# A change to a kernel

A Trainium2 kernel in Tile. Each change is traced through the code before it is run; then its result is given, and at the end why.

## The inputs

From the reference program:

~~~python
kernel_name = 'mk_gnn_ffn_d4_gnn_r32_202eb6'
~~~

The reference program's inputs, by name, type and shape:

~~~text
x: float32 [3125, 256]
src: int32 [50000]
dst: int32 [50000]
L0_gnn_W: float32 [256, 256]
L0_gnn_att_src: float32 [4, 64]
L0_gnn_att_dst: float32 [4, 64]
L0_gnn_bias: float32 [256]
L0_ffn_router_w: float32 [8, 256]
L0_ffn_w1: float32 [8, 256, 256]
L0_ffn_b1: float32 [8, 256]
L0_ffn_w2: float32 [8, 256, 256]
L0_ffn_b2: float32 [8, 256]
L1_gnn_W1: float32 [256, 256]
L1_gnn_a1_src: float32 [4, 64]
L1_gnn_a1_dst: float32 [4, 64]
L1_gnn_W2: float32 [256, 256]
L1_gnn_a2_src: float32 [1, 256]
L1_gnn_a2_dst: float32 [1, 256]
L1_ffn_U_i: float32 [256, 256]
L1_ffn_V_i: float32 [256, 256]
L1_ffn_b_i: float32 [256]
L1_ffn_U_f: float32 [256, 256]
L1_ffn_V_f: float32 [256, 256]
L1_ffn_b_f: float32 [256]
L1_ffn_U_c: float32 [256, 256]
L1_ffn_V_c: float32 [256, 256]
L1_ffn_b_c: float32 [256]
L1_ffn_U_o: float32 [256, 256]
L1_ffn_V_o: float32 [256, 256]
L1_ffn_b_o: float32 [256]
L2_gnn_W1: float32 [256, 256]
L2_gnn_b1: float32 [256]
L2_gnn_W2: float32 [256, 256]
L2_gnn_b2: float32 [256]
L2_gnn_W3: float32 [256, 256]
L2_gnn_b3: float32 [256]
L2_ffn_Wr: float32 [256, 8]
L2_ffn_br: float32 [8]
L2_ffn_ln_g: float32 [8, 256]
L2_ffn_ln_b: float32 [8, 256]
L2_ffn_W1: float32 [8, 256, 1024]
L2_ffn_b1: float32 [8, 1024]
L2_ffn_W2: float32 [8, 1024, 256]
L2_ffn_b2: float32 [8, 256]
L3_gnn_W: float32 [256, 256]
L3_ffn_Wg: float32 [256, 8]
L3_ffn_bg: float32 [8]
L3_ffn_W1: float32 [8, 256, 512]
L3_ffn_b1: float32 [8, 512]
L3_ffn_W2: float32 [8, 512, 256]
L3_ffn_b2: float32 [8, 256]
~~~

## The kernel

This version passes the check below. Parts that the changes do not touch are left out, as marked.

~~~python
from contextlib import ExitStack
import concourse.bass as bass
import concourse.tile as tile
from concourse import mybir
from concourse.ap import dram_disjoint_views
from concourse._compat import with_exitstack
from concourse.masks import make_identity
F32 = mybir.dt.float32
I32 = mybir.dt.int32
BF16 = mybir.dt.bfloat16
FP16 = mybir.dt.float16
AF = mybir.ActivationFunctionType
ALU = mybir.AluOpType
AX = mybir.AxisListType
PSUM = bass.MemoryType.PSUM
DRAM = bass.MemoryType.DRAM
P = 128
N = 3125
NT = 25
NP = NT * P
LAST = N - (NT - 1) * P
D = 256
KD = D // P
NH, HC = 4, 64
E = 8
EP, ET = 125, 400
DUMP = NP * NP
GRP = 5
WIN, HALF = 16, 100
CAP, RUN, PICK = 384, 32, 25
# ... lines 31 to 37 stand in the diff
EACH = NP + P
FOUR = 4
SLOTS = (2 * N + E * (P - 1)) // P
# ... lines 41 to 46 stand in the diff
NEG = -1.0e30
# ... lines 48 to 56 stand in the diff
        self.tc, self.nc, self.w, self.out = tc, tc.nc, w, out
        nc = tc.nc
        const = ctx.enter_context(tc.tile_pool(name="const", bufs=1))
        dram = ctx.enter_context(tc.tile_pool(name="dram", bufs=1, space=DRAM))
        self.x = const.tile([P, NT, D], F32, name="x")
        self.ident = const.tile([P, P], F32, name="ident")
        make_identity(nc, self.ident)
        self.ones = const.tile([P, P], F32, name="ones")
# ... lines 65 to 71 stand in the diff
        nc.vector.memset(self.real, 1.0)
        nc.vector.tensor_reduce(self.real[:, NT - 1 :], self.ident[:, 0:LAST], AX.X, ALU.add)
        self.slots = dram.tile([E * EACH, D + 1], F32, name="slots")
        self.results = dram.tile([2 * NP + SLOTS * P, D], F32, name="results")
        self.after = const.tile([P, P], F32, name="after")
        nc.gpsimd.affine_select(
            out=self.after, in_=self.ones, compare_op=ALU.is_gt, fill=0.0, base=0,
            pattern=[[1, P]], channel_multiplier=-1,
        )
        self.from_ = const.tile([P, GROUPED, MANY], I32, name="from")
        self.within = const.tile([P, GROUPED, MANY], F32, name="within")
        self.places = const.tile([P, GROUP], F32, name="places")
        nc.gpsimd.iota(
            self.places, pattern=[[1, GROUP]], base=0, channel_multiplier=0,
            allow_small_or_imprecise_dtypes=True,
# ... lines 87 to 95 stand in the diff
        return ctx.enter_context(self.tc.tile_pool(name=name, bufs=bufs, **kw))
    def load(self, pool, name, shape, rearrange=None, **kw):
        t = pool.tile(shape, F32, name=name)
        src = self.w[name]
        self.nc.sync.dma_start(t, src.rearrange(rearrange, **kw) if rearrange else src)
        return t
    def load_matrix(self, pool, name, cols):
        return self.load(pool, name, [P, KD, cols], "(k p) o -> p k o", p=P)
    def load_row(self, pool, name, cols):
        t = pool.tile([P, cols], F32, name=name)
        self.nc.sync.dma_start(t, self.w[name].to_broadcast([P, cols]))
# ... lines 107 to 111 left out
        for t0 in range(0, NT - 1, 6):
# ... lines 113 to 125 left out
    def norm_stats(self, pool, src):
        nc, few = self.nc, 5
        made = []
# ... lines 129 to 152 left out
        nc, shape = self.nc, list(to.shape)
# ... lines 154 to 183 left out
        dram = self.pool(ctx, "tabdram", 1, space=DRAM)
# ... lines 185 to 193 left out
        def number(name, pattern, rows=P, to=None, channel=0):
# ... lines 195 to 238 left out
        for m, cut in ((HALF, slice(0, 2)), (GROUPED, slice(2, 3))):
# ... lines 240 to 246 left out
        rows = c.tile([HALF, 3, MANY], I32, name="rows")
# ... lines 248 to 289 left out
        self.found = keep.tile([GROUPED, 1], F32, name="found")
# ... lines 291 to 293 left out
        for of, to in ((source, self.from_), (rel, self.within)):
# ... lines 295 to 306 left out
        part = c.tile(sides, I32, name="part")
        low = c.tile(sides, F32, name="low")
        nc.vector.tensor_scalar(part, raw[:, :, :, 0], P - 1, None, op0=ALU.bitwise_and)
        nc.vector.tensor_copy(low, part)
        high = c.tile(sides, F32, name="high")
# ... lines 312 to 325 left out
        nc.vector.scalar_tensor_tensor(key, high, float(WIN), rel, op0=ALU.mult, op1=ALU.add)
# ... lines 327 to 330 left out
        for name, of in (("relt", rel), ("lowt", low), ("keyt", key)):
# ... lines 332 to 345 left out
    def count_degrees(self, ctx, c):
# ... lines 347 to 349 left out
        odd = relt.rearrange("p (q two) j -> p q two j", two=2)[:, :, 1, :]
        out = c.tile([P, HALF, TILES], FP16, name="outside")
        nc.vector.tensor_scalar(out, odd, 0.0, float(WIN), op0=ALU.is_ge, op1=ALU.mult)
        nc.vector.tensor_add(odd, odd, out)
        pd = one.tile([P, 512], F32, name="pd")
        quarter = HALF // 10
        four = [P, quarter, 2 * WIN, 2 * TILES]
        pairs = relt.rearrange("p (q two) j -> p q (two j)", two=2)
        def some(q0):
# ... lines 359 to 363 left out
            for q in range(q0, q0 + quarter):
                t, r = divmod(q, 4)
                for j in range(2 * TILES):
                    nc.tensor.matmul(
                        pd[r * 32 : (r + 1) * 32, t : t + 1], hot[:, q - q0, :, j], self.ones16,
                        start=(j == 0), stop=(j == 2 * TILES - 1), tile_position=(0, r * 32),
# ... lines 370 to 394 stand in the diff
        for t0, n in spans(4):
            pr = psum.tile([P, 512], F32, name="tp")
            for j in range(n):
                nc.tensor.transpose(
                    pr[:, j * P : (j + 1) * P],
                    col[:, t0 + j : t0 + j + 1].to_broadcast([P, P]), self.ident,
                )
            nc.scalar.copy(to[:, t0 * P : (t0 + n) * P], pr[:, : n * P])
    def table(self, keep):
        nc = self.nc
        with ExitStack() as ctx:
# ... lines 406 to 409 left out
            out = self.pool(ctx, "tabout", 2)
            keys = NT * WIN
            few, two = 8, 2
# ... lines 413 to 419 stand in the diff
                        lo = lows.tile(four, BF16, name="lo")
                        of = self.lowt[:, w : w + few, :]
                        nc.vector.tensor_tensor(
                            lo, of.rearrange("p (q two) j -> p q (two j)", two=two).unsqueeze(2)
# ... lines 424 to 467 left out
            before = c.tile([P, P], F32, name="before")
# ... lines 469 to 519 left out
    def degrees(self, ctx, c, wk, di):
# ... lines 521 to 528 left out
        parts = []
        for name, op, value in (
            ("tile", ALU.logical_shift_right, 7), ("row", ALU.bitwise_and, P - 1)
        ):
            nc.vector.tensor_scalar(half, di, value, None, op0=op)
            part = c.tile([EP, ET], F32, name=name)
            nc.vector.tensor_copy(part, half)
            parts.append(part)
        pd = psum.tile([P, 512], F32, name="pd")
        eight = 8
        for t0 in range(0, ET, eight):
            hot = []
            for part, size in zip(parts, (NT, P)):
                three = [EP, eight, size]
                to = wk.tile(three, BF16, name=f"hot{size}")
                nc.vector.tensor_tensor(
                    to, iota[:EP, :size].unsqueeze(1).to_broadcast(three),
                    part[:, t0 : t0 + eight].unsqueeze(2).to_broadcast(three), op=ALU.is_equal,
                )
                hot.append(to)
            for i in range(eight):
                nc.tensor.matmul(
                    pd[:, :NT], hot[1][:, i, :], hot[0][:, i, :],
                    start=(t0 + i == 0), stop=(t0 + i == ET - 1),
                )
        nc.vector.tensor_scalar(self.deg, pd[:, :NT], 1.0, None, op0=ALU.add)
    def table_columns(self, pool, t0, n, width, loops, few=GRP):
        nc = self.nc
# ... lines 557 to 563 stand in the diff
            for t in range(t0, t0 + n):
                if loops and s <= t < s + m:
                    own = c[:, t - s, (t - t0) * P : (t - t0 + 1) * P]
                    nc.vector.tensor_add(own, own, self.ident)
            groups.append(c)
# ... lines 569 to 576 stand in the diff
        nc.sync.dma_start(wt[:, :, :D], self.w[name].rearrange("(k p) o -> p k o", p=P))
        for i, a in enumerate(att):
# ... lines 579 to 584 left out
            nc.vector.tensor_reduce(
                wt[:, :, D + i * nh : D + (i + 1) * nh], prod, AX.X, ALU.add
            )
        return wt
    def values(self, psum, xt, wt, hv, t):
        ph = psum.tile([P, 512], F32, name="tp")
        cols = wt.shape[-1]
        self.product(ph[:, :cols], xt, wt)
        self.nc.scalar.copy(hv[:, t, :], ph[:, :cols])
    def prepare(self, pool, psum, name, nh, hv):
# ... lines 595 to 597 left out
        most = pool.tile([P, nh], F32, name=name + "most")
# ... lines 599 to 605 left out
        pm = psum.tile([P, 512], F32, name="tp")
# ... lines 607 to 620 left out
        for t0, n in spans(5):
# ... lines 622 to 629 left out
        wide, two = 4, min(nh, 2)
        cpool = self.pool(ctx, name + "c", 5)
# ... lines 632 to 646 left out
        for i, (t0, n) in enumerate(chunks):
# ... lines 648 to 670 left out
        for piece in rest:
# ... lines 672 to 675 left out
        low = pool.tile([P, NT, nh], F32, name=name + "low")
        nc.vector.tensor_scalar(low, den, TINY, None, op0=ALU.is_gt)
        nc.vector.tensor_scalar(low, low, -1.0, 1.0, op0=ALU.mult, op1=ALU.add)
        nc.vector.tensor_mul(low, low, need.unsqueeze(2).to_broadcast([P, NT, nh]))
        count = pool.tile([P, 1], F32, name=name + "count")
# ... lines 681 to 684 left out
    def attend4(self, ctx, name, psum, hv, prepared, loops, need, flag, done, ready=None):
# ... lines 686 to 689 left out
        accp = self.pool(ctx, name + "acc", 2, space=PSUM)
# ... lines 691 to 761 left out
        accp = self.pool(ctx, name + "acc", 6, space=PSUM)
# ... lines 763 to 766 left out
            return [accp.tile([P, 512], F32, name="acc") for j in range(n)]
# ... lines 768 to 784 left out
    def gnn0(self, experts):
        nc, x = self.nc, self.x
        with ExitStack() as ctx:
# ... lines 788 to 792 left out
            with ExitStack() as inner:
# ... lines 794 to 800 left out
                work = self.pool(early, "tabwork", 1)
# ... lines 802 to 806 left out
                nc.sync.dma_start(self.results[2 * NP : 2 * NP + P, :], z[:, :D])
                nc.sync.dma_start(self.slots[0:P, :], z)
                stats = self.norm_stats(pc, x)
                xts = {}
                def turn(t):
                    xn = pw.tile([P, D], F32, name="xn")
                    self.normed(xn, x, stats, t)
                    xts[t] = pw.tile([P, KD, P], F32, name="xt")
                    xts["normed"] = nc.vector.scalar_tensor_tensor(
                        x[:, t, :], x[:, t, :], -1.0, xn, op0=ALU.add, op1=ALU.add
                    ).ins
                    return self.transposed(psum, xts[t], xn)
                self.in_line(turn, lambda t: self.values(psum, xts[t], wt, hv, t))
                self.edges_by_column(work, keep, xts["normed"], *edges)
                prepared = self.prepare(prep, psum, "g0a", NH, hv)
# ... lines 822 to 828 stand in the diff
                    nc.scalar.mul(rows[:, h, :], num[:, h, :], inv[:, h : h + 1])
                r = rows.rearrange("p h c -> p (h c)")
                nc.vector.tensor_add(r, r, bias)
                grown = wk.tile([P, D], F32, name="grown")
                nc.scalar.activation(grown, r, AF.Exp)
                nc.scalar.activation(r, r, AF.Relu)
                nc.vector.tensor_add(x[:, t, :], x[:, t, :], r)
                nc.vector.scalar_tensor_tensor(
                    x[:, t, :], grown, 1.0, x[:, t, :], op0=ALU.min, op1=ALU.add
                )
            with ExitStack() as inner:
                psum = self.pool(inner, "g0aps", 2, space=PSUM)
                self.attend4(
                    inner, "g0a", psum, hv, prepared, True, self.real, 1, done, experts.front
                )
                experts.plan(self.pool(inner, "g0plan", 1))
# ... lines 845 to 870 left out
                        xts[t] = pw.tile([P, KD, P], F32, name="xt")
# ... lines 872 to 875 left out
                    rows = wk.tile([P, NH, HC], F32, name="rows")
# ... lines 877 to 887 left out
            def done(t, num, inv):
                nc.vector.scalar_tensor_tensor(
                    x[:, t, :], num, inv, x[:, t, :], op0=ALU.mult, op1=ALU.add
                )
# ... lines 892 to 896 left out
        ph = psum.tile([P, 512], F32, name="tp")
# ... lines 898 to 901 left out
        for a, to in ((att[0], a_src), (att[1], a_dst)):
# ... lines 903 to 912 left out
        wide = 3
        cw = wide * P
        cpool = self.pool(ctx, name + "c", 6)
        one = self.pool(ctx, name + "one", 1)
        two = self.pool(ctx, name + "two", 2)
        accp = self.pool(ctx, name + "acc", 1, space=PSUM)
        psum = self.pool(ctx, name + "ps", 3, space=PSUM)
        for t0, n in spans(wide):
# ... lines 921 to 997 left out
                rows = two.tile([P, NH, HC], F32, name="rows")
# ... lines 999 to 1024 left out
                    xt = pw.tile([P, KD, P], F32, name="xt")
# ... lines 1026 to 1028 left out
            def done(t, rows):
                r = rows.rearrange("p h c -> p (h c)")
                nc.vector.tensor_add(r, r, bias)
                neg = wk.tile([P, D], F32, name="neg")
                nc.vector.tensor_scalar(neg, r, 0.0, None, op0=ALU.min)
                nc.scalar.activation(neg, neg, AF.Exp)
                nc.vector.tensor_scalar(r, r, 0.0, -1.0, op0=ALU.max, op1=ALU.add)
                nc.vector.tensor_add(r, r, neg)
                nc.vector.tensor_add(x[:, t, :], x[:, t, :], r)
            self.attend(ctx, "gen_g0a", NH, True, hv, scores, done)
    def gnn1_general(self):
        nc, x = self.nc, self.x
        with ExitStack() as ctx:
# ... lines 1042 to 1046 left out
            with ExitStack() as first:
                c1 = self.pool(first, "gen_g1const1", 1)
                hv1, scores1 = self.layer_tiles(c1, "gen_g1a", NH)
                with ExitStack() as inner:
# ... lines 1051 to 1056 left out
                    for t in range(NT):
                        xn = pw.tile([P, D], F32, name="xn")
                        self.normed(xn, x, stats, t)
                        xt = pw.tile([P, KD, P], F32, name="xt")
                        self.transposed(psum, xt, xn)
                        self.project(pw, psum, xt, t, wt, att, NH, hv1, scores1)
                psum2 = self.pool(first, "gen_g1ps2", 1, space=PSUM)
                def between(t, rows):
                    r = rows.rearrange("p h c -> p (h c)")
                    nc.vector.tensor_scalar(r, r, 0.0, None, op0=ALU.max)
                    xt = wk.tile([P, KD, P], F32, name="ht")
                    self.transposed(psum2, xt, r)
                    self.project(wk, psum2, xt, t, wt2, att2, 1, hv2, scores2)
                self.attend(first, "gen_g1a", NH, False, hv1, scores1, between)
            def done(t, rows):
                nc.vector.tensor_add(
                    x[:, t, :], x[:, t, :], rows.rearrange("p h c -> p (h c)")
                )
            self.attend(ctx, "gen_g1b", 1, False, hv2, scores2, done)
    def convolve(self, cpool, accp, loops, hs, done, apart=None):
# ... lines 1077 to 1105 stand in the diff
        step, waiting = 0, []
        def later(t0, n):
            for lag, piece in ready(t0, n):
                waiting.append((step + lag, piece))
            waiting.sort(key=lambda entry: entry[0])
        if apart:
            apart.later = later
        for t0 in range(0, dense, wide):
# ... lines 1114 to 1140 stand in the diff
        with ExitStack() as ctx:
            c = self.pool(ctx, name + "const", 1)
            last = self.pool(ctx, name + "hs", 1)
            cpool = self.pool(ctx, name + "c", 3)
# ... lines 1145 to 1156 stand in the diff
            disc = c.tile([P, NT], F32, name="disc")
            if loops:
# ... lines 1159 to 1178 stand in the diff
                xts[t] = wk.tile([P, KD, P], F32, name="xt")
                if bias is not None:
                    nc.vector.tensor_add(x[:, t, :], x[:, t, :], bias)
                return self.transposed(psum, xts[t], xn)
# ... lines 1183 to 1201 stand in the diff
                    for f in range(KD):
# ... lines 1203 to 1211 stand in the diff
                    pt = psum.tile([P, 512], F32, name="tp")
                    xt = wk.tile([P, KD, P], F32, name="xt")
                    for k in range(KD):
                        cut = slice(k * P, (k + 1) * P)
                        nc.tensor.transpose(pt[:, cut], agg[:, cut], self.ident)
# ... lines 1217 to 1255 stand in the diff
        J = D // Q
        W = NG * J
        G, L = GROUPS, CHUNK
        T = G * R * L
        with ExitStack() as ctx:
            c = self.pool(ctx, name + "const", 1)
            us = self.load(c, "lstm_u", [P, KD, Q, W], "(k p) q g j -> p k q (g j)", p=P)
            vs = self.load(c, "lstm_v", [P, KD, Q, W], "p k q g j -> p k q (g j)")
# ... lines 1264 to 1268 left out
            for t, first, rest in ((us, 0.5, 1.0), (vs, 0.25, 0.5)):
                for cut, factor in ((slice(0, 2 * J), first), (slice(2 * J, W), rest)):
# ... lines 1271 to 1280 left out
            def quarters(pz, stationary, moving, start, stop):
                for q in range(Q):
                    s = stationary[q] if isinstance(stationary, list) else stationary
                    m = moving if len(moving.shape) == 2 else moving[:, q, :]
                    made = nc.tensor.matmul(
# ... lines 1286 to 1289 left out
            with ExitStack() as inner:
                wk = self.pool(inner, name + "projwork", 3)
                xt = self.pool(inner, name + "projx", 1).tile([P, KD, NP], F32, name="xt")
# ... lines 1293 to 1384 left out
                last = wk.tile([P, 1], F32, name="last")
# ... lines 1386 to 1393 left out
                count = wk.tile([P, 1], F32, name="count")
# ... lines 1395 to 1408 left out
                    po = psum.tile([P, 512], F32, name="po")
# ... lines 1410 to 1417 left out
class Gathered:
    def __init__(self, net, places, rows, hs, loops, start, each, delay, whole, done):
        self.net, self.rows, self.hs, self.loops, self.done = net, rows, hs, loops, done
# ... lines 1421 to 1442 left out
    def upto(self, share):
        while self.next < NT and (
            self.delay + (self.next + 1 - self.start) * self.each <= share * self.whole
        ):
            self.tile(self.next)
            self.next += 1
    def tile(self, t):
        net, nc = self.net, self.net.nc
        four = [P, QUAD * MANY, GROUP]
        hot = self.hots.tile(four, F32, name="hot")
        w = (t - APART) * QUAD
        within = net.within[:, w : w + QUAD, :].rearrange("p g j -> p (g j)")
        nc.vector.tensor_tensor(
            hot, within.unsqueeze(2).to_broadcast(four),
            net.places.unsqueeze(1).to_broadcast(four), op=ALU.is_equal,
# ... lines 1458 to 1467 stand in the diff
                n = base + j * QUAD + g
                nc.tensor.matmul(
                    acc[g * GROUP : (g + 1) * GROUP, :D], hot[:, g * MANY + j, :], self.got[n],
                    start=(j == 0 and not self.loops), stop=(j == MANY - 1),
                    tile_position=(0, g * GROUP), skip_group_check=True,
                )
                self.fetch(n + 1 + BEHIND)
        self.done(t, acc[:, :D])
class Experts:
    def __init__(self, net, ctx, name, hid, router, w1, b1, w2, b2, bias=None, gain=None,
                 shift=None, keep_tokens=False, weighted=True, store=False,
                 few=2):
        self.net, self.nc, self.tc, self.name, self.hid = net, net.nc, net.tc, name, hid
# ... lines 1481 to 1483 left out
        self.ctx, self.few, self.mats = ctx, few, [None, None]
# ... lines 1485 to 1496 left out
        self.upto = c.tile([P, E], F32, name="upto")
# ... lines 1498 to 1520 left out
        for i, (each, base) in enumerate(((FOUR, 0), (P // FOUR, 0), (P // FOUR, P))):
# ... lines 1522 to 1533 left out
            if i == 0:
                self.spare = c.tile([P, 1], F32, name="spare")
                nc.vector.tensor_mul(number, mine, self.first)
                nc.vector.tensor_reduce(self.spare, number, AX.X, ALU.add)
# ... lines 1538 to 1545 left out
    def begin(self, ctx):
        self.wk = self.net.pool(ctx, self.name + "front", 2)
        self.big = self.net.pool(ctx, self.name + "frontrows", 4 // self.few)
        self.nc.vector.tensor_copy(self.upto, self.first)
        self.sent = 0
    def open_weights(self, which):
        nc, size = self.nc, 2 * self.hid
# ... lines 1553 to 1563 stand in the diff
        nc, n = self.nc, len(src)
        mv = self.wk.tile([P, self.few, 2], F32, name="mv")
        for j, x in enumerate(src):
# ... lines 1567 to 1569 left out
        rstd = self.wk.tile([P, self.few], F32, name="rstd")
        if self.few == 2:
# ... lines 1572 to 1575 left out
        for j, x in enumerate(src):
# ... lines 1577 to 1579 left out
    def front(self, psum, t0, n):
        nc, net, wk, x = self.nc, self.net, self.wk, self.net.x
        few = self.few
        ts = slice(t0, t0 + n)
        src = [x[:, t, :] for t in range(t0, t0 + n)]
        got = {}
        def norm():
            rows = got["rows"] = self.big.tile([P, few, 2, D + 1], F32, name="rows")
# ... lines 1588 to 1647 left out
            nc.vector.tensor_copy(got["rows"][:, :n, :, D], self.rows_to[:, ts, :])
# ... lines 1649 to 1654 left out
            end = wk.tile([P, 3], F32, name="end")
            nc.vector.tensor_reduce(end, ends, AX.X, ALU.add)
            block = wk.tile([P, 3], I32, name="block")
# ... lines 1658 to 1675 left out
                zeros = self.big.tile([P, few, 2, D + 1], F32, name="rows")
# ... lines 1677 to 1702 left out
        count = pool.tile([P, E], F32, name="count")
# ... lines 1704 to 1707 left out
        tiles = pool.tile([P, E], F32, name="tiles")
        nc.vector.tensor_copy(tiles, whole)
        last = pool.tile([P, E], F32, name="last")
# ... lines 1711 to 1719 left out
        experts = pool.tile([P, E], F32, name="experts")
# ... lines 1721 to 1739 left out
        left = pool.tile([P, SLOTS], F32, name="left")
# ... lines 1741 to 1745 left out
        nc.vector.tensor_scalar(self.valid, left, self.place, None, op0=ALU.is_gt)
# ... lines 1747 to 1759 left out
        nc.vector.tensor_scalar(start, start, float(P), None, op0=ALU.mult)
# ... lines 1761 to 1766 left out
    def weights(self, pool):
# ... lines 1768 to 1782 left out
        for r in range(2):
# ... lines 1784 to 1788 left out
            nc.vector.tensor_reduce(share[:, :, r], mine, AX.X, ALU.add)
# ... lines 1790 to 1792 left out
    def run(self, planned=False):
        nc, net, tc, x = self.nc, self.net, self.tc, self.net.x
        hid = self.hid
        nhc = hid // P
        wide = min(hid, 512)
# ... lines 1798 to 1804 stand in the diff
            share, comb = self.share, self.sel
            inner = ctx.enter_context(ExitStack())
            xp = net.pool(inner, self.name + "x", 4)
            wk = net.pool(inner, self.name + "work", 2)
# ... lines 1809 to 1813 left out
            def load(i):
                e = nc.values_load(
                    self.regs[0:1, i, 0:1], SP_ONLY, min_val=0, max_val=E - 1,
                    skip_runtime_bounds_check_because="clamped on the chip",
                )
                at = nc.values_load(
                    self.regs[0:1, i, 2:3], SP_ONLY, min_val=0, max_val=E * EACH - P,
                    skip_runtime_bounds_check_because="clamped on the chip",
                )
                rows = xp.tile([P, D + 1], F32, name="slots")
                nc.sync.dma_start(rows, net.slots[bass.ds(at, P), :])
                par = xp.tile([P, pcols], F32, name="par")
                nc.sync.dma_start(
                    par, self.params[bass.ds(e, 1), :, :].rearrange("e p c -> (e p) c")
                )
                state[i] = {"rows": rows, "par": par}
            def turn(i):
                st = state[i]
                xt = st["xt"] = wk.tile([P, KD, P], F32, name="xt")
                pt = psum.tile([P, 512], F32, name="tp")
                for k in range(KD):
# ... lines 1835 to 1837 left out
                    part = pt[:, k * P : (k + 1) * P]
# ... lines 1839 to 1846 left out
                to = st["to"] = wk.tile([P, 1], I32, name="to")
# ... lines 1848 to 1860 left out
                    ph = psh.tile([P, 512], F32, name="ph")
# ... lines 1862 to 1883 left out
                py = psy.tile([P, 512], F32, name="py")
# ... lines 1885 to 1899 left out
                ct = wk.tile([E, P], F32, name="ct")
# ... lines 1901 to 1944 left out
def last_blocks(net, name):
    with ExitStack() as part:
        f2 = Experts(
            net, part, "f2" + name, 1024, "L2_ffn_Wr", "L2_ffn_W1", "L2_ffn_b1", "L2_ffn_W2",
            "L2_ffn_b2", bias="L2_ffn_br", gain="L2_ffn_ln_g", shift="L2_ffn_ln_b",
        )
        net.gcn(
            "g2" + name, [f"L2_gnn_W{i}" for i in (1, 2, 3)], [f"L2_gnn_b{i}" for i in (1, 2, 3)],
            True, f2, gather=not name,
        )
        f2.run()
    with ExitStack() as part:
        f3 = Experts(
            net, part, "f3" + name, 512, "L3_ffn_Wg", "L3_ffn_W1", "L3_ffn_b1", "L3_ffn_W2",
            "L3_ffn_b2", bias="L3_ffn_bg", weighted=False, store=True,
        )
# ... lines 1961 to 1966 stand in the diff
    with ExitStack() as part:
        f0 = first_experts(net, part, "f0general")
        net.gnn0_general()
        with ExitStack() as ctx:
            psum = net.pool(ctx, "gen_f0ps", 2, space=PSUM)
            f0.begin(ctx)
# ... lines 1973 to 1979 stand in the diff
    last_blocks(net, "general")
@with_exitstack
def gnn_ffn_kernel(ctx: ExitStack, tc: tile.TileContext, w, out: bass.AP):
    net = Net(ctx, tc, w, out)
    nc = tc.nc
    with ExitStack() as part:
        f0 = first_experts(net, part, "f0")
        net.gnn0(f0)
        f0.run(planned=True)
# ... lines 1989 to 1991 left out
    with ExitStack() as part:
        c = net.pool(part, "last", 1)
        total = c.tile([1, 1], F32, name="total")
        nc.vector.tensor_reduce(total, net.flags, AX.X, ALU.add)
# ... lines 1996 to 2018 left out
    for name, parts in (
        ("f0", ["L0_ffn_b1"]), ("f2", ["L2_ffn_b1", "L2_ffn_ln_g", "L2_ffn_ln_b"]),
        ("f3", ["L3_ffn_b1"]),
    ):
# ... lines 2023 to 2025 left out
    for part, to in (("U", "lstm_u"), ("V", "lstm_v"), ("b", "lstm_b")):
# ... lines 2027 to 2050 left out
~~~

## The check

Each version is built for the chip and then run in the instruction-level simulator with its race detector on. The run must end, and the outputs must be finite and agree with the reference within bounds. A version can fail by a data race, a semaphore race, a deadlock, NaN or inf, wrong values, a read of memory that it has not written, or a refusal by the build. The simulator fills memory that was never written with NaN and refuses most reads of bytes that still belong to an earlier tile. Tile gives a tile its slot at its first write; tiles of one tag take their slots in the order in which the code first writes them, while other ready work may be reordered; a deadlock over slots is found when the kernel is built. The race detector takes semaphore waits and drains, with what follows from them, as order. Queue order serves between TensorE's matmuls and transposes, except in the row-tile case below; on another engine it does not order a compute instruction's write after an earlier compute instruction's read, whatever the distance. It also counts as data races, when nothing orders them, two engines on one PSUM bank and 32-partition quadrant, reads included; two matmuls from different row tiles of one tiling mode into one bank and quadrant; and two Pool instructions in which different Q7 cores both read or both write the same 16 partitions, the cores being counted from each operand's start partition. A wait on an engine's compute instruction covers its earlier compute instructions. Most reads of SBUF or PSUM bytes last written under another tensor's name are refused, padding included.

## Change 1, to the kernel above

~~~diff
--- before.py
+++ after.py
@@ -31,7 +31,7 @@
 TILES = CAP // P
 GROUP, MANY = 32, 5
 QUAD = P // GROUP
-APART = 16
+APART = 18
 GROUPED = (NT - APART) * QUAD
 BEHIND = 22
 RUNS = -(-(EP * ET // RUN + 1 + (MANY - 1) * (P // RUN)) // 16) * 16
@@ -41,6 +41,7 @@
 PE_ONLY, SP_ONLY = (mybir.EngineType.PE,), (mybir.EngineType.SP,)
 GROUPS, CHUNK = 2, 49
 ROUNDS = 5
+PARTS = 3
 SKIP = 20
 TOL = 2.0**-16
 EPS = 1e-5
@@ -48,9 +49,9 @@
 TINY = 1e-25
 def spans(width):
     return [(t, min(width, NT - t)) for t in range(0, NT, width)]
-def even_spans(width):
-    count = -(-NT // width)
-    cuts = [-(-NT * i // count) for i in range(count + 1)]
+def even_spans(width, tiles=NT):
+    count = -(-tiles // width)
+    cuts = [-(-tiles * i // count) for i in range(count + 1)]
     return [(a, b - a) for a, b in zip(cuts, cuts[1:])]
 class Net:
     def __init__(self, ctx, tc, w, out):
@@ -65,7 +66,7 @@
         nc.vector.memset(self.ones, 1.0)
         self.expo = const.tile([P, NT], F32, name="expo")
         nc.vector.memset(self.expo, -0.5)
-        self.flags = const.tile([1, 6], F32, name="flags")
+        self.flags = const.tile([1, 7], F32, name="flags")
         nc.vector.memset(self.flags, 0.0)
         self.deg = const.tile([P, NT], F32, name="deg")
         self.real = const.tile([P, NT], F32, name="real")
@@ -87,9 +88,14 @@
         )
         self.rows = [dram.tile([NP, D], F32, name=f"rows{i}") for i in range(4)]
         self.ct = dram.tile([DUMP + P, 1], F32, name="ct")
+        self.ct16 = dram.tile([DUMP, 1], BF16, name="ct16")
+        self.ident16 = const.tile([P, P], BF16, name="ident16")
+        nc.vector.tensor_copy(self.ident16, self.ident)
         self.slot_views = dram_disjoint_views(self.slots, 8)
         self.result_views = dram_disjoint_views(self.results, 4)
-        self.ctm = self.ct[0:DUMP, :].rearrange("(t p d) o -> p t (d o)", p=P, d=NP)
+        self.use_table(self.ct16)
+    def use_table(self, of):
+        self.ctm = of[0:DUMP, :].rearrange("(t p d) o -> p t (d o)", p=P, d=NP)
     def pool(self, ctx, name, bufs, **kw):
         if "space" not in kw:
             kw["reuse_waits"] = "tile"
@@ -370,25 +376,29 @@
                     )
         def sums():
             nc.vector.tensor_scalar(self.deg, pd[:, :NT], 1.0, None, op0=ALU.add)
-            matched = c.tile([P, 2], F32, name="matched")
+            matched = c.tile([P, 3], F32, name="matched")
+            most = c.tile([P, NT], F32, name="most")
+            nc.vector.tensor_scalar(most, pd[:, :NT], 256.0, None, op0=ALU.is_gt)
+            nc.vector.tensor_reduce(matched[:, 2:3], most, AX.X, ALU.add)
             nc.vector.tensor_reduce(matched[:, 0:1], pd[:, :NT], AX.X, ALU.add)
             nc.vector.tensor_reduce(matched[:, 1:2], pd[:, APART:NT], AX.X, ALU.add)
             pm = one.tile([P, 512], F32, name="pm")
-            for i in range(2):
+            for i in range(3):
                 nc.tensor.matmul(
                     pm[:1, i : i + 1], matched[:, i : i + 1], self.ones[:, 0:1],
                     start=True, stop=True,
                 )
             nc.tensor.matmul(
-                pm[:1, 2:3], self.found, self.ones[:GROUPED, 0:1], start=True, stop=True
+                pm[:1, 3:4], self.found, self.ones[:GROUPED, 0:1], start=True, stop=True
             )
             nc.vector.tensor_scalar(
                 self.flags[:, 0:1], pm[:1, :1], -1.0, float(EP * ET), op0=ALU.mult, op1=ALU.add
             )
             left = self.flags[:, 5:6]
-            nc.vector.tensor_copy(left, pm[:1, 2:3])
+            nc.vector.tensor_copy(left, pm[:1, 3:4])
             nc.vector.tensor_sub(left, pm[:1, 1:2], left)
             nc.vector.tensor_scalar(left, left, 0.0, None, op0=ALU.max)
+            nc.vector.tensor_copy(self.flags[:, 6:7], pm[:1, 2:3])
         return [lambda q0=q0: some(q0) for q0 in range(0, HALF, quarter)] + [sums]
     def on_all_partitions(self, to, col, psum):
         nc = self.nc
@@ -413,7 +423,7 @@
             block = 3 * P // WIN
             for w0 in range(0, 2 * HALF, block):
                 n = min(block, 2 * HALF - w0)
-                cols = out.tile([P, NT, block * WIN], F32, name="cols")
+                cols = out.tile([P, NT, block * WIN], BF16, name="cols")
                 for w in range(w0, w0 + n):
                     if w % few == 0:
                         four = [P, few // two, P, two * TILES]
@@ -557,7 +567,7 @@
         groups = []
         for s in range(0, NT, few):
             m = min(few, NT - s)
-            c = pool.tile([P, few * width], F32, name="c").rearrange("p (s d) -> p s d", s=few)
+            c = pool.tile([P, few * width], self.ctm.dtype, name="c").rearrange("p (s d) -> p s d", s=few)
             nc.sync.dma_start(
                 c[:, :m, : n * P], self.ctm[:, s : s + m, t0 * P : (t0 + n) * P]
             )
@@ -569,8 +579,23 @@
         return [groups[s // few][:, s % few, : n * P] for s in range(NT)]
     def put_rows(self, to, src, t0, n):
         self.nc.scalar.dma_start(
-            to[t0 * P : (t0 + n) * P, :].rearrange("(t p) d -> p t d", p=P), src[:, t0 : t0 + n, :]
-        )
+            to[t0 * P : (t0 + n) * P, :].rearrange("(t p) d -> p t d", p=P), src[:, :n, :]
+        )
+    def parted(self, pool, to, src, t0, n):
+        nc = self.nc
+        for j in range(0, n, 3):
+            m = min(3, n - j)
+            high, mid, low = [to[:, t0 + j : t0 + j + m, i, :] for i in range(PARTS)]
+            left = pool.tile([P, 3, D], F32, name="left")[:, :m, :]
+            nc.vector.tensor_copy(high, src[:, j : j + m, :])
+            nc.vector.tensor_sub(left, src[:, j : j + m, :], high)
+            nc.vector.tensor_copy(mid, left)
+            nc.vector.tensor_sub(low, left, mid)
+    @staticmethod
+    def parts(hs, s):
+        return [hs[:, s, i, :] for i in range(PARTS)] if len(hs.shape) == 4 else [hs[:, s, :]]
+    def unit(self, hs):
+        return self.ident16 if len(hs.shape) == 4 else self.ident
     def attention_weights(self, pool, name, att, nh):
         nc = self.nc
         wt = pool.tile([P, KD, D + 2 * nh], F32, name=name + "x")
@@ -822,7 +847,8 @@
                 early.close()
                 self.table(keep)
             experts.begin(ctx)
-            experts.open_weights(0)
+            for load in experts.open_weights(0):
+                load()
             def done(t, num, inv):
                 rows = wk.tile([P, NH, HC], F32, name="rows")
                 for h in range(NH):
@@ -1077,29 +1103,32 @@
         wide = 4
         dense = apart.start if apart else NT
         step = 0
-        for t0 in range(0, dense, wide):
-            n = min(wide, dense - t0)
+        for t0, n in even_spans(wide, dense):
             cols = self.table_columns(cpool, t0, n, wide * P, False)
             acc = [accp.tile([P, wide * P], F32, name=f"acc{f}") for f in range(KD)]
             for s in range(NT):
+                parts = self.parts(hs, s)
                 for f in range(KD):
-                    lhs = hs[:, s, f * P : (f + 1) * P]
-                    self.nc.tensor.matmul(
-                        acc[f][:, : n * P], lhs, cols[s], start=(s == 0), stop=(s == NT - 1)
-                    )
-                    if loops and t0 <= s < t0 + n:
-                        cut = slice((s - t0) * P, (s - t0 + 1) * P)
-                        self.nc.tensor.matmul(
-                            acc[f][:, cut], lhs, self.ident, start=False, stop=(s == NT - 1),
-                            skip_group_check=True,
+                    for i, part in enumerate(parts):
+                        lhs = part[:, f * P : (f + 1) * P]
+                        made = self.nc.tensor.matmul(
+                            acc[f][:, : n * P], lhs, cols[s], start=(s == 0 and i == 0),
+                            stop=(s == NT - 1), skip_group_check=True,
                         )
-                step += 1
+                        if loops and t0 <= s < t0 + n:
+                            cut = slice((s - t0) * P, (s - t0 + 1) * P)
+                            self.nc.tensor.matmul(
+                                acc[f][:, cut], lhs, self.unit(hs), start=False,
+                                stop=(s == NT - 1), skip_group_check=True,
+                            )
+                step += n
                 if apart:
-                    apart.upto(step / (dense / wide * NT))
+                    with self.tc.issue_after(made.ins):
+                        apart.upto(step / (dense * NT))
             done(t0, n, acc)
         if apart:
             apart.upto(2)
-    def convolve_rows(self, cpool, accp, loops, hs, done, ready, apart=None):
+    def convolve_rows(self, cpool, accp, loops, hs, done, ready, loads, apart=None):
         nc = self.nc
         wide = 2
         dense = apart.start if apart else NT
@@ -1114,27 +1143,40 @@
             n = min(wide, dense - t0)
             cols = self.table_columns(cpool, t0, n, wide * P, False, few=4 * GRP // wide)
             acc = [accp.tile([P, 4 * P], F32, name=f"acc{t}") for t in range(n)]
+            def add(t, lhs, s, start=False, stop=False):
+                if len(hs.shape) == 3:
+                    return nc.tensor.matmul(
+                        acc[t][:, :D], lhs, hs[:, s, :], start=start, stop=stop
+                    )
+                nc.tensor.matmul(
+                    acc[t], lhs, hs[:, s, 0:2, :].rearrange("p i d -> p (i d)"), start=start,
+                    stop=stop, skip_group_check=True,
+                )
+                return nc.tensor.matmul(
+                    acc[t][:, D:], lhs, hs[:, s, 2, :], start=False, stop=stop,
+                    skip_group_check=True,
+                )
             for s in range(NT):
                 for t in range(n):
-                    nc.tensor.matmul(
-                        acc[t][:, :D], cols[s][:, t * P : (t + 1) * P], hs[:, s, :],
-                        start=(s == 0), stop=(s == NT - 1 and not loops),
+                    made = add(
+                        t, cols[s][:, t * P : (t + 1) * P], s, s == 0, s == NT - 1 and not loops
                     )
                 step += 1
                 if apart:
-                    apart.upto(step / (-(-dense // wide) * NT))
+                    with self.tc.issue_after(made.ins):
+                        apart.upto(step / (-(-dense // wide) * NT))
+                while loads and loads[0][0] <= step:
+                    loads.pop(0)[1]()
                 while waiting and waiting[0][0] <= step:
                     waiting.pop(0)[1]()
             for t in range(n):
                 if loops:
-                    nc.tensor.matmul(
-                        acc[t][:, :D], self.ident, hs[:, t0 + t, :], start=False, stop=True
-                    )
-                done(t0 + t, acc[t][:, :D])
+                    add(t, self.unit(hs), t0 + t, stop=True)
+                done(t0 + t, [acc[t][:, i * D : (i + 1) * D] for i in range(len(hs.shape) - 2)])
             later(t0, n)
         if apart:
             apart.upto(2)
-        for _, piece in waiting:
+        for _, piece in loads + waiting:
             piece()
     def gcn(self, name, weights, biases, loops, experts, gather=True):
         nc, x = self.nc, self.x
@@ -1145,12 +1187,14 @@
             accp = self.pool(ctx, name + "acc", 2, space=PSUM)
             psum = self.pool(ctx, name + "ps", 3, space=PSUM)
             places = Gathered.pools(self, ctx, name) if gather else None
+            shape, kind = ([P, NT, PARTS, D], BF16) if gather else ([P, NT, D], F32)
             experts.begin(ctx)
             inner = ctx.enter_context(ExitStack())
-            wk = self.pool(inner, name + "work", 4)
+            wk = self.pool(inner, name + "work", 3)
+            fresh = self.pool(inner, name + "fresh", 1)
             if len(weights) > 1:
                 other = self.pool(inner, name + "hs2", 1)
-                aggs = self.pool(inner, name + "agg", 2)
+                aggs = self.pool(inner, name + "agg", 1)
             wts = [self.load_matrix(c, w, D) for w in weights]
             bs = [self.load(c, b, [P, KD]) for b in biases[:-1]]
             bias = self.load_row(c, biases[-1], D) if biases else None
@@ -1159,20 +1203,23 @@
                 nc.gpsimd.tensor_tensor(disc, self.deg, self.expo, op=ALU.pow)
                 dis = other.tile([P, NP], F32, name="dis")
             else:
-                experts.open_weights(0)
-                experts.open_weights(1)
                 some = c.tile([P, NT], F32, name="some")
                 nc.vector.tensor_scalar(some, self.deg, -1.0, 0.0, op0=ALU.add, op1=ALU.is_gt)
                 nc.vector.tensor_scalar(disc, self.deg, -1.0, 1.0, op0=ALU.add, op1=ALU.max)
                 nc.gpsimd.tensor_tensor(disc, disc, self.expo, op=ALU.pow)
                 nc.vector.tensor_mul(disc, disc, some)
             stats = self.norm_stats(c, x)
-            hs = last.tile([P, NT, D], F32, name="hs")
+            hs = last.tile(shape, kind, name="hs")
             rows = list(self.rows) if loops else self.rows[3:]
             xts = {}
-            def put(src, t0, n):
-                if gather:
-                    self.put_rows(rows[0], src, t0, n)
+            def rows_of(to, t0, n):
+                if not gather:
+                    return to[:, t0 : t0 + n, :], lambda: None
+                new = fresh.tile([P, 5, D], F32, name="new")[:, :n, :]
+                def end():
+                    self.put_rows(rows[0], new, t0, n)
+                    self.parted(fresh, to, new, t0, n)
+                return new, end
             def turn(t):
                 xn = wk.tile([P, D], F32, name="xn")
                 self.normed(xn, x, stats, t)
@@ -1183,19 +1230,22 @@
             def use(t):
                 ph = psum.tile([P, 512], F32, name="tp")
                 self.product(ph[:, :D], xts[t], wts[0])
-                nc.scalar.mul(hs[:, t, :], ph[:, :D], disc[:, t : t + 1])
+                if t % 5 == 0:
+                    xts["new"] = rows_of(hs, t, 5)
+                new, end = xts["new"]
+                nc.scalar.mul(new[:, t % 5, :], ph[:, :D], disc[:, t : t + 1])
                 if t % 5 == 4:
-                    put(hs, t - 4, 5)
+                    end()
             self.in_line(turn, use)
             if loops:
                 self.on_all_partitions(dis, disc, psum)
             for i in range(len(weights) - 1):
-                after = (other, last)[i].tile([P, NT, D], F32, name="hs")
+                after = (other, last)[i].tile(shape, kind, name="hs")
                 source = rows.pop(0)
-                def next_layer(t, xt, i=i, after=after):
+                def next_layer(t, xt, to, i=i):
                     po = psum.tile([P, 512], F32, name="tp")
                     self.product(po[:, :D], xt, wts[i + 1])
-                    nc.scalar.mul(after[:, t, :], po[:, :D], disc[:, t : t + 1])
+                    nc.scalar.mul(to, po[:, :D], disc[:, t : t + 1])
                 def done(t0, n, acc, i=i, after=after, next_layer=next_layer):
                     w = n * P
                     agg = aggs.tile([P, KD, 4 * P], F32, name="agg")
@@ -1203,9 +1253,10 @@
                         a = agg[:, f, :w]
                         nc.vector.tensor_mul(a, acc[f][:, :w], dis[:, t0 * P : t0 * P + w])
                         nc.scalar.activation(a, a, AF.Relu, bias=bs[i][:, f : f + 1])
+                    new, end = rows_of(after, t0, n)
                     for j in range(n):
-                        next_layer(t0 + j, agg[:, :, j * P : (j + 1) * P])
-                    put(after, t0, n)
+                        next_layer(t0 + j, agg[:, :, j * P : (j + 1) * P], new[:, j, :])
+                    end()
                 def done_apart(t, acc, i=i, after=after, next_layer=next_layer):
                     agg = wk.tile([P, D], F32, name="xn")
                     nc.scalar.mul(agg, acc, disc[:, t : t + 1])
@@ -1217,39 +1268,44 @@
                         nc.scalar.activation(
                             xt[:, k, :], pt[:, cut], AF.Relu, bias=bs[i][:, k : k + 1]
                         )
-                    next_layer(t, xt)
-                    put(after, t, 1)
+                    new, end = rows_of(after, t, 1)
+                    next_layer(t, xt, new[:, 0, :])
+                    end()
                 apart = (
                     Gathered(
                         self, places, source, hs, loops, APART + 1 - i, 25.1, 36.0 - 24.0 * i,
-                        245.0 + 8.0 * (1 - i), done_apart,
+                        205.0, done_apart,
                     )
                     if gather else None
                 )
                 self.convolve(cpool, accp, loops, hs, done, apart)
                 hs = after
             inner.close()
-            if loops:
-                experts.open_weights(0)
-            def add(t, acc):
-                nc.vector.scalar_tensor_tensor(
-                    x[:, t, :], acc, disc[:, t : t + 1], x[:, t, :], op0=ALU.mult, op1=ALU.add
-                )
+            loads = experts.open_weights(0)
+            if not loops:
+                loads += experts.open_weights(1)
+            loads = [(5 + i * 180 // len(loads), load) for i, load in enumerate(loads)]
+            def add(t, accs):
+                for acc in accs:
+                    nc.vector.scalar_tensor_tensor(
+                        x[:, t, :], acc, disc[:, t : t + 1], x[:, t, :],
+                        op0=ALU.mult, op1=ALU.add,
+                    )
             def ready(t0, n):
                 pieces = experts.front(psum, t0, n)
                 lags = [1] + [9 + 2 * j for j in range(n)] + [14, 18]
                 return zip(lags + [21] * (len(pieces) - len(lags)), pieces)
             def add_apart(t, acc):
-                add(t, acc)
+                add(t, [acc])
                 if t % 2 == 1 or t == NT - 1:
                     apart.later(t - t % 2, t % 2 + 1)
             apart = (
                 Gathered(
-                    self, places, rows[0], hs, loops, APART + 2, 33.0, 12.0, 270.0, add_apart
+                    self, places, rows[0], hs, loops, APART + 1, 33.0, 12.0, 250.0, add_apart
                 )
                 if gather else None
             )
-            self.convolve_rows(cpool, accp, loops, hs, add, ready, apart)
+            self.convolve_rows(cpool, accp, loops, hs, add, ready, loads, apart)
     def recurrence(self, name, general=False):
         nc, x = self.nc, self.x
         Q, R, NG = 4, 32, 3
@@ -1458,10 +1514,11 @@
         )
         acc = self.psum.tile([P, 512], F32, name="edgeacc")
         if self.loops:
-            nc.tensor.matmul(
-                acc[:, :D], net.ident, self.hs[:, t, :], start=True, stop=False,
-                skip_group_check=True,
-            )
+            for i, part in enumerate(net.parts(self.hs, t)):
+                nc.tensor.matmul(
+                    acc[:, :D], net.unit(self.hs), part, start=(i == 0), stop=False,
+                    skip_group_check=True,
+                )
         base = (t - self.start) * QUAD * MANY
         for j in range(MANY):
             for g in range(QUAD):
@@ -1553,11 +1610,13 @@
         with self.tc.using_default_side("right"):
             pool = self.net.pool(self.ctx, self.name + f"w{which}", 1)
             t = self.mats[which] = pool.tile([P, E * size], F32, name="w")
-        for e in range(E):
-            nc.sync.dma_start(
+        return [
+            lambda e=e: nc.sync.dma_start(
                 t[:, e * size : (e + 1) * size].rearrange("p (k o) -> p k o", k=size // self.cols(which)),
                 self.net.w[self.names[which]][e].rearrange("(k p) o -> p k o", p=P),
             )
+            for e in range(E)
+        ]
     def cols(self, which):
         return D if which else self.hid
     def normalized(self, src, dsts):
@@ -1798,7 +1857,8 @@
         pcols = self.params.shape[-1]
         with ExitStack() as ctx:
             if self.mats[1] is None:
-                self.open_weights(1)
+                for load in self.open_weights(1):
+                    load()
             if not planned:
                 self.plan(net.pool(ctx, self.name + "plan", 1))
             w1, w2 = self.mats
@@ -1961,6 +2021,7 @@
         net.gcn("g3" + name, ["L3_gnn_W"], [], False, f3, gather=not name)
         f3.run()
 def general(net):
+    net.use_table(net.ct)
     net.load_x()
     net.zero_table()
     net.build_table()
@@ -1973,7 +2034,8 @@
             for t0, n in spans(4):
                 for piece in f0.front(psum, t0, n):
                     piece()
-        f0.open_weights(0)
+        for load in f0.open_weights(0):
+            load()
         f0.run()
     net.gnn1_general()
     net.recurrence("gen_l", general=True)
~~~

### Trace

1. Hunks in order.
- Constants: `APART` goes 16→18, so `GROUPED` goes 36→28. `PARTS = 3` is new. `even_spans` takes a tile count.
- `flags` gets 7 columns. `ct16` and `ident16` are new, and `use_table` sets `ctm`.
- `sums`: `matched` has 3 columns, `most` is new, and `pm` uses columns 0..3.
- `cols` and tag "c" become BF16 on the main path.
- `put_rows` reads `src[:, :n, :]`. `parted`, `parts` and `unit` are new.
- `open_weights` returns lambdas, and its callers run them.
- `convolve`: even spans, a loop over parts, `issue_after`.
- `convolve_rows`: `add`, `loads`, and two halves of one bank.
- `gcn`: `hs` is `[P, NT, 3, D]` BF16, pool "fresh" is new, and there are fewer work buffers. The Gathered starts are `APART + 1 - i` and, in the last layer, `APART + 1`.
- `Gathered.tile` adds own rows by parts. `general` calls `use_table(net.ct)`.

2. Flags. `pm[:1, 2:3]` is written by the third trip of `for i in range(3)`, and column 3 by `self.found`. `found` is `[GROUPED, 1]`, now 28 partitions, matching `self.ones[:GROUPED, 0:1]`. Each matmul has `start=True`, which clears bits over the bank but leaves the data (the Trainium skill, PSUM page), so columns 0 to 2 keep their values. `flags[:, 6:7]` is filled before the later reduce. No fault here.

3. Table dtype. `ctm` views `ct16` on the main path. `cols` is BF16 and the "c" tiles take `self.ctm.dtype`, so neither side of the visible read casts. The store of `cols` lies in left-out lines. Counts up to 256 are exact in BF16, and `most` flags degrees above 256. A `tensor_add(own, own, self.ident)` on a BF16 `own` would mix BF16 and F32 on VectorE, which converts streams to fp32; `convolve` and `convolve_rows` pass `loops` as False, so they do not reach it. How `attend4` uses the columns is also left out.

4. `parted`. Are three parts enough? high = bf16(src), left = src − high in F32, mid = bf16(left), low = left − mid. That is about 24 bits. For n=5 the chunks are j=0, m=3 and j=3, m=2, and both fit `left` `[P, 3, D]`. `new` holds 5 tiles. In `use`, t=0,5,...,20 opens it and t%5==4 ends it, so t=24 closes the last group. All slices are written before `put_rows`.

5. `convolve`, i=0: dense = 19, count = 5, cuts 0,4,8,12,16,19. i=1: dense = 18, cuts 0,4,8,11,15,18. Width is at most 512 fp32, one bank. `start=(s == 0 and i == 0)` occurs once per bank, and later parts accumulate. Identity and `hs` are both BF16. The share reaches 1 through `step += n`, and `upto(2)` completes the remainder: 36 + 6·25.1 = 186.6 ≤ 410.

6. Can `issue_after(made.ins)` close a cycle? Its edges go from an already traced matmul to PE instructions traced later. The dense matmuls that free "c" slots do not read `new`, `tp` or `edgeacc`. The acc slots wait only on an earlier `done`. No backward edge appears.

7. `convolve_rows` PSUM: the first matmul writes all 512 columns with `start`, and the third part adds to `acc[t][:, D:]` with `start=False`, where bits are set. `done` gets 2 slices for a 4-D `hs` and 1 for 3-D, and `add` sums both. In `Gathered.tile` the own rows set bits on all quadrants before the column tiles add. Those use `tile_position=(0, g * GROUP)`, one row tile.

8. Weights: the lambdas bind `e` and close over `t` and `size`. With 8 loads the steps are 5..162; with 16 the last is 5 + 15·180//16 = 173. Both fall under 250 steps, and leftovers run at the end. All are traced before `run`.

9. Space: each `hs` grows from 25600 to 38400 B, "c" falls from 3·10240 to 3·5120 B, and agg loses one 4096 B buffer. Gathered and expert pools are partly unseen, so the total cannot be formed.

10. Last layer, tile pairing. The dense part does `for t0 in range(0, dense, wide)` with wide = 2. Dense is now `APART + 1` = 19. First trip t0=0, n=2; middle t0=8, n=2; last t0=18, n = min(2, 1) = 1. That trip ends with `later(18, 1)`.

The gathered part covers t = 19..24. `add_apart` runs `if t % 2 == 1 or t == NT - 1: apart.later(t - t % 2, t % 2 + 1)`. At t=19 this is `later(18, 2)`, at 21 `later(20, 2)`, at 23 `later(22, 2)`, at 24 `later(24, 1)`. Before the change the start was 16 + 2 = 18, even, so pairs met cleanly. Now tile 18 is handed over twice.

11. Does anything drop the duplicate? `later` appends every piece of `ready(t0, n)` to `waiting` and never looks at t0. `front` takes `src = [x[:, t, :] for t in range(t0, t0 + n)]` with no guard.

12. When does each run? Gathered tile 19 is traced once 12 + 33 ≤ share·250, share 0.18, step 45. Its front pieces follow within about 21 steps. `x[:, 18, :]` gets its `add` only in `done` after step 250. So `front(18, 2)` normalizes and routes tile 18 without its convolution term, and `front(18, 1)` later routes it again from the right value. This trace order is kept through the dependences on `x`.

13. Effect: 128 tokens enter `slots` twice, once stale, with the same kind of destination row in the D column. The running counts `upto` (tensor) grow for both. Both copies go through the experts and target the same rows of `results`. Where stale and final routing differ, the stale copy can sit in a later expert and be the last writer. The extra 256 rows also use up the `SLOTS` = (6250 + 1016)//128 = 56 bound. The same start serves g3, so f3 repeats this. The scatter lines are left out. If `result_views` leaves two such scatters unordered, a DRAM race would be the form instead.

14. Weighing: the arithmetic, PSUM flags and slots hold. The double handover of tile 18, first from an unfinished `x`, is certain on every schedule. Nothing printed makes the stale copies harmless. The forecast is finite but wrong rows in tile 18, with a DRAM race on `results` as second candidate.

Verdict before the run: it gives wrong values (chance of passing: 10 in 100).

### Result

The version produced NaN or inf.

~~~text
NonfiniteError: slots_76 has 3084 nan elements, 9.375%
~~~

## Trying a fix

Step 10 found it: tile 18 is handed over twice. 3084 is 12 rows of `D + 1` = 257 in a `slots` tile of 128, likely rows left unwritten when the extra tokens shift the padding. The last start, `APART + 1` = 19, must be even, as `add_apart` pairs tiles.

~~~diff
--- before.py
+++ after.py
@@ -1302,5 +1302,5 @@
             apart = (
                 Gathered(
-                    self, places, rows[0], hs, loops, APART + 1, 33.0, 12.0, 250.0, add_apart
+                    self, places, rows[0], hs, loops, APART + 2, 33.0, 12.0, 250.0, add_apart
                 )
                 if gather else None
~~~

With start 20 the dense pairs end at `later(18, 2)` and the gathered part hands over (20, 2), (22, 2) and (24, 1), so each of 25 tiles is routed once. The last gathered tile needs 12 + 5·33 = 177 of 250. At most two fronts overlap, and no tile grows. The remaining risk is a fault hidden behind the NaN, such as a race or bound in the BF16 path of `g3` or the left-out padding lines. Chance of passing: 84 in 100.

The patched version passed the check.

The run confirms that handing tile 18 over once is enough. How the padding shifted stays a guess at left-out lines, and the patched version was not run on a chip. The patch cures the fault by keeping the offset `APART + 2` of the version before: tile 19, gathered both in that version and in the change, now moves to the dense loop. "must be even" holds only for the printed parity test; counting parity from `apart.start` in `add_apart` is another place to mend.

## Why change 1 failed

`add_apart` pairs by absolute parity, so its groups meet the dense loop's last group only where the gathered part starts on an even tile. Before the change `APART + 2` was 18, which protected these lines. Neither `later` nor the printed part of `front` checks for a tile already handed over.

The NaN is the simulator's fill. A chip (not run) would read leftover DRAM there, likely including the destination in column D, and tile 18 would still be routed from an unfinished `x`.

The trace in hindsight. Steps 10 to 12 reached the real fault, and their numbers hold: the two calls of `later` with tile 18, share 0.18, step 45 and the late `add` after step 250. Steps 13 and 14 went wrong on its form. Step 13 noted that the running counts grow and that the `SLOTS` bound is used up, but drew its outcomes only from `results`. Step 14 then forecast "finite but wrong rows in tile 18", which takes every row that an expert reads to be finite.

The read side was printed: `load` takes P whole rows at `at`. So was a sign that filling is done apart from the token rows: `front` makes a `zeros` tile, and `begin` resets `self.upto` and `self.sent`. Asking who writes all 128 rows of each block once the counters are disturbed would have put unwritten memory ahead of wrong values, since the experts read `slots` before the outputs are compared. The exact count of rows could not have been had from the printed lines.

Step 9 also passed over the new `fresh` pool (`new` 5120 B, `left` 3072 B) and the drop of the work pool from 4 to 3 buffers.

To carry over. When a change moves the start of a loop whose body groups items by absolute parity, list every group handed over on both sides of the split and check that each item occurs once. If one occurs twice and feeds running counters, ask next which rows the consumer reads that nobody wrote.
